# A change to a kernel

A Trainium2 kernel in Tile. Each change is traced through the code before it is run; then its result is given, and at the end why.

## The inputs

From the reference program:

~~~python
kernel_name = 'mk_conv_preact_d4_conv_nchw96_d9a9c3'
~~~

The reference program's inputs, by name, type and shape:

~~~text
x: float32 [4, 96, 128, 128]
L0_conv_in_proj_w: float32 [192, 96]
L0_conv_conv_w: float32 [96, 1, 3, 3]
L0_conv_conv_b: float32 [96]
L0_conv_x_proj_w: float32 [2, 8, 96]
L0_conv_dt_proj_w: float32 [2, 96, 6]
L0_conv_dt_proj_b: float32 [2, 96]
L0_conv_A_logs: float32 [192, 1]
L0_conv_Ds: float32 [192]
L0_conv_out_norm_w: float32 [96]
L0_conv_out_norm_b: float32 [96]
L0_conv_out_proj_w: float32 [96, 96]
L0_conv_scale_w: float32 [1, 96, 1, 1]
L1_conv_conv0_w: float32 [32, 32, 3, 3]
L1_conv_conv0_b: float32 [32]
L1_conv_conv05_w: float32 [64, 64, 1, 1]
L1_conv_conv05_b: float32 [64]
L1_conv_conv1_w: float32 [64, 64, 1, 1]
L1_conv_conv1_b: float32 [64]
L1_conv_conv2_w: float32 [96, 96, 3, 3]
L1_conv_conv2_b: float32 [96]
L1_conv_alpha_w1: float32 [8, 32]
L1_conv_alpha_b1: float32 [8]
L1_conv_alpha_w2: float32 [1, 8]
L1_conv_alpha_b2: float32 [1]
L1_conv_gfreq_w1: float32 [8, 32]
L1_conv_gfreq_b1: float32 [8]
L1_conv_gfreq_w2: float32 [128, 8]
L1_conv_gfreq_b2: float32 [128]
L1_conv_gsp_w1: float32 [8, 32]
L1_conv_gsp_b1: float32 [8]
L1_conv_gsp_w2: float32 [64, 8]
L1_conv_gsp_b2: float32 [64]
L1_conv_gfft_w1: float32 [8, 32]
L1_conv_gfft_b1: float32 [8]
L1_conv_gfft_w2: float32 [128, 8]
L1_conv_gfft_b2: float32 [128]
L2_conv_weight: float32 [96, 96, 3, 3]
L2_conv_bias: float32 [96]
L2_conv_offset_w: float32 [18, 96, 3, 3]
L2_conv_offset_b: float32 [18]
L2_conv_mask_w: float32 [9, 96, 3, 3]
L2_conv_mask_b: float32 [9]
L3_conv_ln_w: float32 [96]
L3_conv_ln_b: float32 [96]
L3_conv_in_w: float32 [4, 384, 96]
L3_conv_conv_w: float32 [4, 192, 4]
L3_conv_conv_b: float32 [4, 192]
L3_conv_xp_w: float32 [4, 38, 192]
L3_conv_dt_w: float32 [4, 192, 6]
L3_conv_dt_b: float32 [4, 192]
L3_conv_A_log: float32 [4, 192, 16]
L3_conv_Dp: float32 [4, 192]
L3_conv_out_w: float32 [4, 96, 192]
~~~

## The kernel

This version passes the check below. Parts that the changes do not touch are left out, as marked.

~~~python
from contextlib import ExitStack
from types import SimpleNamespace
import numpy as np
import concourse.bass as bass
import concourse.tile as tile
from concourse import mybir
from concourse._compat import with_exitstack
F32 = mybir.dt.float32
F32R = mybir.dt.float32r
I32 = mybir.dt.int32
AF = mybir.ActivationFunctionType
ALU = mybir.AluOpType
AX = mybir.AxisListType
PSUM = bass.MemoryType.PSUM
DRAM = bass.MemoryType.DRAM
C, H, W = 96, 128, 128
L = H * W
CH = 512
NCH = L // CH
PAD = 4
HW = 64
LQ = HW * HW
DS = 16
R6 = 6
NG = 12
MAGIC = 12582912.0
EXP_LN = "natural_log_exp_and_others"
def lanes(ap, n):
    return ap.unsqueeze(2).to_broadcast([ap.shape[0], ap.shape[1], n])
def image(ap):
    return ap.rearrange("c (h w) -> c h w", w=W)
class Net:
    def __init__(self, tc, a):
        self.tc, self.nc, self.a = tc, tc.nc, a
    def load(self, pool, src, shape, name, bufs=None):
        t = pool.tile(shape, F32, name=name, tag=name, bufs=bufs)
        self.nc.sync.dma_start(out=t, in_=src)
        return t
    def constants(self, pool):
        a = self.a
        self.ident = self.load(pool, a["k_ident"], [128, 128], "ident")
        self.gavg = self.load(pool, a["k_gavg"], [C, C], "gavg")
        self.cavg = self.load(pool, a["k_cavg"], [C, C], "cavg")
        self.ones = self.load(pool, a["k_ones"], [C, C], "ones")
        self.eps = pool.tile([128, 1], F32, name="eps")
        self.nc.vector.memset(self.eps, 1e-5)
    def stats_tile(self, pool):
        return pool.tile([C, NCH, 6], F32, name="stats", tag="stats", bufs=2)
    def group_norm(self, stats, pool, psum, tag):
        nc = self.nc
        mv = pool.tile([C, 2], F32, name="gn_mv", tag="gn_mv", bufs=2)
        nc.vector.bn_aggr(mv, stats.rearrange("c n s -> c (n s)"))
        pg = psum.tile([C, CH], F32, name="gn_p", tag=tag)
        nc.tensor.matmul(out=pg[:, 0:1], lhsT=self.gavg, rhs=mv[:, 0:1], start=True, stop=True)
        d = pool.tile([C, 4], F32, name="gn_d", tag="gn_d", bufs=2)
# ... lines 56 to 59 left out
        pv = psum.tile([C, CH], F32, name="gn_p", tag=tag)
        nc.tensor.matmul(out=pv[:, 0:1], lhsT=self.gavg, rhs=d[:, 3:4], start=True, stop=True)
        s = pool.tile([C, 4], F32, name="gn_s", tag="gn_s", bufs=2)
        nc.scalar.activation(s[:, 2:3], pv[:, 0:1], AF.Sqrt, bias=self.eps[:C], scale=1.0)
        nc.vector.reciprocal(s[:, 0:1], s[:, 2:3])
        nc.vector.tensor_mul(s[:, 3:4], d[:, 0:1], s[:, 0:1])
        nc.vector.tensor_scalar_mul(s[:, 1:2], s[:, 3:4], -1.0)
        return s[:, 0:1], s[:, 1:2], mv[:, 0:1]
    def normalise(self, dst, src, scale, shift):
        nc = self.nc
        step = 2048
        for i in range(L // step):
            s = slice(i * step, (i + 1) * step)
            if i % 2:
                nc.scalar.activation(dst[:, s], src[:, s], AF.Identity, bias=shift, scale=scale)
            else:
                nc.vector.tensor_scalar(dst[:, s], src[:, s], scale, shift, ALU.mult, ALU.add)
    def conv9(self, ps, wt, src, r0, nr=CH // W):
        p3 = ps.rearrange("m (r w) -> m r w", w=W)
        taps = [(0, 0)] + [(y, x) for y in (-1, 0, 1) for x in (-1, 0, 1) if (y, x) != (0, 0)]
        for n, (y, x) in enumerate(taps):
            ra, rb = max(r0, -y), min(r0 + nr, H - y)
            ca, cb = max(0, -x), min(W, W - x)
            self.nc.tensor.matmul(
                out=p3[:, ra - r0 : rb - r0, ca:cb],
# ... lines 85 to 88 left out
            )
    def softplus(self, out, tmp, ps, bias):
        nc = self.nc
        nc.scalar.activation(tmp, ps, AF.Abs, bias=bias, scale=1.0)
        nc.scalar.activation(tmp, tmp, AF.Exp, scale=-1.0)
        nc.scalar.activation(tmp, tmp, AF.Ln, bias=1.0, scale=1.0)
        nc.vector.tensor_scalar(out, ps, bias, 0.0, ALU.add, ALU.max)
        nc.gpsimd.tensor_tensor(out, out, tmp, ALU.add)
    def channel_norm(self, y, pool, psum, tag):
        nc = self.nc
        pm = psum.tile([C, CH], F32, name="cn_m", tag=tag)
        nc.tensor.matmul(out=pm, lhsT=self.cavg, rhs=y, start=True, stop=True)
        yc = pool.tile([C, CH], F32, name="cn_y", tag="cn_y")
        nc.vector.tensor_tensor(yc, y, pm, ALU.subtract)
        sq = pool.tile([C, CH], F32, name="cn_s", tag="cn_s")
        nc.scalar.activation(sq, yc, AF.Square)
        pv = psum.tile([C, CH], F32, name="cn_v", tag=tag)
        nc.tensor.matmul(out=pv, lhsT=self.cavg, rhs=sq, start=True, stop=True)
        nc.scalar.activation(sq, pv, AF.Ln, bias=self.eps[:C], scale=1.0)
        nc.scalar.activation(sq, sq, AF.Exp, scale=-0.5)
        nc.gpsimd.tensor_tensor(yc, yc, sq, ALU.mult)
        return yc
    def new_image(self, pool):
        return pool.tile([C, L + PAD], F32, name="img", tag="img")
    def layer0(self, xin):
        tc, nc, a = self.tc, self.nc, self.a
        xn = self.new_image(self.img)
        sz_d = self.dram.tile([C, L], F32, name="sz_d", tag="sz_d")
# ... lines 117 to 122 left out
        with ExitStack() as es:
            scratch = es.enter_context(tc.tile_pool(name="l0x", bufs=1))
            wp = es.enter_context(tc.tile_pool(name="l0w", bufs=1))
            ps = es.enter_context(tc.tile_pool(name="l0p", bufs=2, space=PSUM))
# ... lines 127 to 131 left out
            xpd = wp.tile([R6, 2, C], F32, name="l0_xpd")
            nc.sync.dma_start(out=xpd, in_=a["L0_conv_x_proj_w"][:, 0:R6, :].rearrange("k r c -> r k c"))
            wc = wp.tile([C, 9, C], F32, name="l0_wc")
# ... lines 135 to 138 left out
            negA = wp.tile([C, 2], F32, name="l0_A")
            nc.scalar.activation(negA, v[:, 3:5], AF.Exp)
            nc.vector.tensor_scalar_mul(negA, negA, -1.0)
            dsum = wp.tile([C, 1], F32, name="l0_D")
            nc.vector.tensor_add(dsum, v[:, 5:6], v[:, 6:7])
            wd = wp.tile([C, 2, C], F32, name="l0_wd")
            wbc = wp.tile([C, 4, C], F32, name="l0_wbc")
            for k in range(2):
                pw = ps.tile([C, CH], F32, name="l0_pw", tag="a")
# ... lines 148 to 157 left out
            with tc.tile_pool(name="l0a", bufs=2) as wa:
                for g in range(8):
                    sz = wa.tile([C, 4, CH], F32, name="l0_sz", tag="sz")
                    for j in range(4):
                        t = 4 * g + j
                        s = slice(t * CH, (t + 1) * CH)
                        pc = ps.tile([C, CH], F32, name="l0_pc", tag="a")
                        self.conv9(pc, wc, xn3, 4 * t)
                        nc.scalar.activation(u[:, s], pc, AF.Silu, bias=v[:, 0:1], scale=1.0)
                        pz = ps.tile([C, CH], F32, name="l0_pz", tag="b")
# ... lines 168 to 174 left out
            with tc.tile_pool(name="l0b", bufs=2) as wb:
                nc.scalar.preload_act_table_set(EXP_LN)
                for k in range(2):
                    prev = None
                    for n in range(NCH):
# ... lines 180 to 182 left out
                        pd = ps.tile([C, CH], F32, name="l0_pd", tag="a")
                        nc.tensor.matmul(out=pd, lhsT=wd[:, k, :], rhs=uc, start=True, stop=True)
                        pB = ps.tile([C, CH], F32, name="l0_pB", tag="b")
                        nc.tensor.matmul(out=pB, lhsT=wbc[:, 2 * k, :], rhs=uc, start=True, stop=True)
                        pC = ps.tile([C, CH], F32, name="l0_pC", tag="c")
                        nc.tensor.matmul(out=pC, lhsT=wbc[:, 2 * k + 1, :], rhs=uc, start=True, stop=True)
                        dl = wb.tile([C, CH], F32, name="l0_dl", tag="dl")
                        tmp = wb.tile([C, CH], F32, name="l0_tmp", tag="tmp")
                        self.softplus(dl, tmp, pd, v[:, 1 + k : 2 + k])
                        dA = wb.tile([C, CH], F32, name="l0_dA", tag="dA")
                        nc.scalar.activation(dA, dl, AF.Exp, scale=negA[:, k : k + 1])
                        du = wb.tile([C, CH], F32, name="l0_du", tag="du")
                        nc.gpsimd.tensor_tensor(du, dl, uc, ALU.mult)
                        nc.vector.tensor_tensor(du, du, pB, ALU.mult)
                        h = wb.tile([C, CH], F32, name="l0_h", tag="h")
# ... lines 198 to 208 left out
                        prev = wb.tile([C, 1], F32, name="l0_e", tag="edge")
# ... lines 210 to 222 left out
                        po = ps.tile([C, CH], F32, name="l0_po", tag="a")
# ... lines 224 to 227 left out
    def layer1(self, x, stats):
        tc, nc, a = self.tc, self.nc, self.a
        mix_d = [self.dram.tile([4, 32, L], F32, name=f"mix{i}", tag=f"mix{i}") for i in range(2)]
        cat_d = self.dram.tile([C, L], F32, name="cat_d", tag="cat_d")
        st1 = self.stats_tile(self.small)
        with ExitStack() as es:
            scratch = es.enter_context(tc.tile_pool(name="l1x", bufs=1))
            wp = es.enter_context(tc.tile_pool(name="l1w", bufs=1))
            w0 = self.load(wp, a["l1_c0T"], [32, 9, 32], "l1_c0")
            wmix = wp.tile([C, 128], F32, name="l1_mix")
# ... lines 238 to 241 left out
            mixb = wp.tile([128, 128], F32, name="l1_mixb")
# ... lines 243 to 247 left out
            ab2 = wp.tile([128, 1], F32, name="l1_ab2")
# ... lines 249 to 254 left out
            g1 = wp.tile([128, 256], F32, name="l1_g1")
            g2 = wp.tile([128, 256], F32, name="l1_g2")
            xn = self.new_image(scratch)
            with tc.tile_pool(name="l1p", bufs=2, space=PSUM) as ps, tc.tile_pool(
                name="l1a", bufs=2
            ) as wa:
                scale, shift, mean = self.group_norm(stats, self.small, ps, "a")
                self.normalise(xn, x, scale, shift)
                gap = wp.tile([C, 1], F32, name="l1_gap")
                nc.vector.tensor_scalar(gap, mean, scale, shift, ALU.mult, ALU.add)
                def hidden(p0, c0, j):
                    ph = ps.tile([128, CH], F32, name="l1_ph", tag="a")
                    nc.tensor.matmul(
                        out=ph[:8, 0:1], lhsT=m1[p0 : p0 + 32, c0 : c0 + 8], rhs=gap[p0 : p0 + 32, :],
                        start=True, stop=True,
                    )
                    hd = wp.tile([8, 1], F32, name=f"l1_h{j}")
                    nc.scalar.activation(hd, ph[:8, 0:1], AF.Relu, bias=b1[:, j : j + 1], scale=1.0)
                    return hd
                def gates(p0, j, o2, n):
                    hd = hidden(p0, 0, j)
                    pg = ps.tile([128, CH], F32, name="l1_pg", tag="a")
                    nc.tensor.matmul(out=pg[:1, :n], lhsT=hd, rhs=m2[:, o2 : o2 + n], start=True, stop=True)
                    row = wp.tile([1, n], F32, name=f"l1_row{j}")
                    nc.vector.tensor_tensor(row, pg[:1, :n], b2[:, o2 : o2 + n], ALU.add)
                    return row
                row = gates(0, 0, 0, 64)
                pq = ps.tile([128, CH], F32, name="l1_pq", tag="b")
                nc.tensor.matmul(out=pq[:32, :32], lhsT=row[:, 32:64], rhs=row[:, 0:32], start=True, stop=True)
                gt = wp.tile([C, 128], F32, name="l1_gt")
# ... lines 285 to 288 left out
                for j, p0 in ((1, 32), (2, 64)):
                    row = gates(p0, j, 64 + 128 * (j - 1), 128)
                    pq = ps.tile([128, CH], F32, name="l1_pq", tag="b")
# ... lines 292 to 303 left out
                hb = wp.tile([8, 128], F32, name="l1_hb")
                nc.vector.tensor_copy(hb, hd.to_broadcast([8, 128]))
                pa = ps.tile([128, CH], F32, name="l1_pa", tag="a")
                nc.tensor.matmul(out=pa[:, 0:1], lhsT=hb, rhs=m2[:, 320:321], start=True, stop=True)
                ph = wp.tile([128, 6], F32, name="l1_phase")
# ... lines 309 to 312 left out
                rn = wp.tile([128, 2], F32, name="l1_rn")
# ... lines 314 to 320 left out
                ev = wp.tile([128, 2, 128], F32, name="l1_ev")
                for j in range(2):
                    nc.vector.tensor_scalar_mul(ev[:, j, :], evec, ph[:, 4 + j : 5 + j])
                pG = ps.tile([128, CH], F32, name="l1_pG", tag="b")
# ... lines 325 to 330 left out
                for g in range(8):
                    cols = slice(g * 2048, (g + 1) * 2048)
                    for i, p0 in enumerate((32, 64)):
                        mx = wa.tile([128, 4, CH], F32, name="l1_mx", tag=f"mx{i}")
                        for j in range(4):
                            t = 4 * g + j
                            pm = ps.tile([128, CH], F32, name="l1_pm", tag="a")
# ... lines 338 to 349 left out
                    c0 = wa.tile([32, 4, CH], F32, name="l1_c0o", tag="c0")
                    for j in range(4):
                        t = 4 * g + j
                        pc = ps.tile([128, CH], F32, name="l1_pc", tag="b")
# ... lines 354 to 360 left out
            with tc.tile_pool(name="l1q", bufs=2, space=PSUM) as ps, tc.tile_pool(
# ... lines 362 to 372 left out
            with tc.tile_pool(name="l1r", bufs=4, space=PSUM) as ps:
                for t in range(NCH):
                    s = slice(t * CH, (t + 1) * CH)
                    pc = ps.tile([C, CH], F32, name="l1_p2", tag="a")
# ... lines 377 to 382 left out
    def spectra(self, mix, dst, real, rs, fd, bias, ps, wt):
# ... lines 384 to 388 left out
        NB = 4
        for ob in range(32 // NB):
            im = wt.tile([128, 4, NB, W], F32, name="sp_in", tag="in")
            for q in range(4):
                nc.sync.dma_start(out=im[:, q], in_=m4[:, q, ob * NB : (ob + 1) * NB, :])
            res = wt.tile([128, NB, W], F32, name="sp_out", tag="out")
            for n in range(NB):
                o = ob * NB + n
                pA = ps.tile([128, 2, 256], F32, name="sp_a", tag="a")
# ... lines 398 to 400 left out
                tA = wt.tile([128, 2, 256], F32, name="sp_ta", tag="ta")
                nc.vector.tensor_copy(tA, pA)
                pB = ps.tile([128, 2, 256], F32, name="sp_b", tag="b")
# ... lines 404 to 410 left out
                tB = wt.tile([128, 2, 128], F32, name="sp_tb", tag="tb")
# ... lines 412 to 416 left out
                pC = ps.tile([128, CH], F32, name="sp_c", tag="c")
                nc.tensor.matmul(out=pC[:nk, :256], lhsT=tB[:, 0, :nk], rhs=r1, start=True, stop=False)
                nc.tensor.matmul(out=pC[:nk, :256], lhsT=tB[:, 1, :nk], rhs=r2, start=False, stop=True)
                tC = wt.tile([128, 256], F32, name="sp_tc", tag="tc")
                nc.vector.tensor_copy(tC[:nk, :], pC[:nk, :256])
                pD = ps.tile([128, CH], F32, name="sp_d", tag="d")
# ... lines 423 to 429 left out
                else:
                    nc.tensor.matmul(out=pD[:, :256], lhsT=tC[:, 0:128], rhs=r1, start=True, stop=False)
                    nc.tensor.matmul(out=pD[:, :256], lhsT=tC[:, 128:256], rhs=r2, start=False, stop=True)
                    sq = wt.tile([128, 256], F32, name="sp_sq", tag="sq")
# ... lines 434 to 437 left out
    def layer2(self, x, stats):
        tc, nc, a = self.tc, self.nc, self.a
        quad_d = self.dram.tile([(H - 1) * W, 4 * C], F32, name="quad_d", tag="quad_d")
        x_d = self.dram.tile([C, L], F32, name="x_d", tag="x_d")
        st1 = self.stats_tile(self.small)
        RB = 32
        K9 = RB * 9
        with ExitStack() as es:
            wp = es.enter_context(tc.tile_pool(name="l2w", bufs=1))
# ... lines 447 to 451 left out
            by = wp.tile([128, H * 9], F32, name="l2_by")
            nc.sync.dma_start(out=by, in_=a["k_by"].partition_broadcast(128))
            idx = wp.tile([128, H * 9], I32, name="l2_idx")
            w4 = wp.tile([128, H * 9, 4], F32, name="l2_w4")
            with tc.tile_pool(name="l2p", bufs=2, space=PSUM) as ps, tc.tile_pool(
                name="l2a", bufs=1
            ) as wa:
# ... lines 459 to 462 left out
                GR = 4
                q4 = quad_d.rearrange("(y x) e -> x y e", x=W)
                for y0 in range(0, H - 1, GR):
                    nr = min(GR, H - 1 - y0)
                    qt = wa.tile([128, GR, 4 * C], F32, name="l2_qt", tag="qt", bufs=2)
                    for r in range(nr + 1):
                        pt = ps.tile([128, 2, C], F32, name="l2_pt", tag="b")
# ... lines 470 to 479 left out
                for blk in range(H // RB):
                    off = wa.tile([128, RB, 41], F32, name="l2_off", tag="off")
                    for t in range(RB // 4):
                        r0 = blk * RB + 4 * t
                        po = ps.tile([128, CH], F32, name="l2_po", tag="a")
                        self.conv9(po[:41, :], woff, xn3, r0)
                        ot = wa.tile([41, CH], F32, name="l2_ot", tag="ot", bufs=2)
# ... lines 487 to 492 left out
                        pt = ps.tile([128, 4, 41], F32, name="l2_pu", tag="c")
# ... lines 494 to 500 left out
                    for ax in range(2):
                        def tmp(nm):
                            return wa.tile([128, K9], F32, name=f"l2_{nm}{ax}", tag=f"{nm}{ax}")
# ... lines 504 to 534 left out
            with tc.tile_pool(name="l2q", bufs=2, space=PSUM) as ps, tc.tile_pool(
                name="l2b", bufs=2
            ) as wb:
                for g in range(H // 4):
                    sT = wb.tile([C, 9, 4, W], F32, name="l2_sT", tag="sT", bufs=2)
                    for r in range(4):
                        row = 4 * g + r
                        gt = wb.tile([128, 9, 4 * C], F32, name="l2_g", tag="g", bufs=3)
# ... lines 543 to 556 left out
                        sm = wb.tile([128, 9, C], F32, name="l2_sm", tag="sm")
                        nc.vector.tensor_tensor(sm, gt[:, :, 0:C], gt[:, :, C : 2 * C], ALU.add)
                        for kb in range(3):
                            pt = ps.tile([C, 3, W], F32, name="l2_pt2", tag="t")
# ... lines 561 to 564 left out
                    pc = ps.tile([C, CH], F32, name="l2_pc", tag="o")
# ... lines 566 to 574 left out
    def layer3_head(self, x, stats):
        tc, nc = self.tc, self.nc
        m_d = self.dram.tile([C, L], F32, name="m_d", tag="m_d")
        with tc.tile_pool(name="l3hp", bufs=2, space=PSUM) as ps, tc.tile_pool(
            name="l3h", bufs=1
        ) as wh:
# ... lines 581 to 584 left out
            cc = wh.tile([C, C], F32, name="l3_cc", tag="cc")
            nc.vector.tensor_copy(cc, xn[:, mid : mid + 1].to_broadcast([C, C]))
            cs = wh.tile([C, 2], F32, name="l3_cs", tag="cs")
            nc.scalar.activation(cs[:, 0:1], xn[:, mid : mid + 1], AF.Square)
            pn = ps.tile([C, CH], F32, name="l3_pn", tag="a")
            nc.tensor.matmul(out=pn[:, 0:1], lhsT=self.ones, rhs=cs[:, 0:1], start=True, stop=True)
            nc.scalar.activation(cs[:, 1:2], pn[:, 0:1], AF.Sqrt)
            for g in range(8):
                for j in range(4):
                    t = 4 * g + j
                    s = slice(t * CH, (t + 1) * CH)
                    sq = wh.tile([C, CH], F32, name="l3_sq", tag="sq", bufs=2)
                    nc.scalar.activation(sq, xn[:, s], AF.Square)
                    pn = ps.tile([C, CH], F32, name="l3_pn", tag="a")
                    nc.tensor.matmul(out=pn, lhsT=self.ones, rhs=sq, start=True, stop=True)
                    pd = ps.tile([C, CH], F32, name="l3_pd", tag="b")
                    nc.tensor.matmul(out=pd, lhsT=cc, rhs=xn[:, s], start=True, stop=True)
                    nc.scalar.activation(sq, pn, AF.Sqrt)
                    nc.vector.tensor_scalar(sq, sq, cs[:, 1:2], 1e-6, ALU.mult, ALU.add)
                    nc.vector.tensor_scalar_mul(sq, sq, 0.7)
                    nc.vector.tensor_tensor(sq, pd, sq, ALU.is_ge)
                    nc.gpsimd.tensor_tensor(xn[:, s], xn[:, s], sq, ALU.mult)
                c = slice(g * 2048, (g + 1) * 2048)
                nc.sync.dma_start(out=m_d[:, c], in_=xn[:, c])
        return m_d
    def transform2(self, src, mat, ps, wt, done):
        nc = self.nc
        s3 = src.rearrange("c (h w) -> h c w", w=W)
        for cb in range(C // 4):
            cs = slice(4 * cb, 4 * cb + 4)
            xt = wt.tile([128, 4, W], F32, name="t2_in", tag="in", bufs=3)
            nc.sync.dma_start(out=xt, in_=s3[:, cs, :])
            p1 = ps.tile([128, 4, 128], F32, name="t2_p1", tag="a")
            for j in range(4):
                nc.tensor.matmul(out=p1[:, j, :], lhsT=xt[:, j, :], rhs=mat, start=True, stop=True)
            t1 = wt.tile([128, 4, 128], F32, name="t2_t1", tag="mid")
            nc.scalar.copy(t1, p1)
            p2 = ps.tile([128, 4, 128], F32, name="t2_p2", tag="b")
            for j in range(4):
                nc.tensor.matmul(out=p2[:, j, :], lhsT=t1[:, j, :], rhs=mat, start=True, stop=True)
            done(cs, p2)
    def layer3(self, m_d, x_d, out):
        tc, nc, a = self.tc, self.nc, self.a
        xd_d = self.dram.tile([C, L], F32, name="xd_d", tag="xd_d")
        yd_d = self.dram.tile([C, L], F32, name="yd_d", tag="yd_d")
        with ExitStack() as es:
            wp = es.enter_context(tc.tile_pool(name="l3w", bufs=1))
            dct = self.load(wp, a["k_dct"], [128, 128], "k_dct")
            dctT = self.load(wp, a["k_dctT"], [128, 128], "k_dctT")
            self.pick2 = wp.tile([128, 32, 2, 64], F32R, name="pick2")
            for q in range(2):
                nc.vector.tensor_tensor(
                    self.pick2[:, :, q, :],
                    lanes(self.ident[:, 32 * q : 32 * q + 32], 64),
                    lanes(self.ident[:, 64 + 32 * q : 96 + 32 * q], 64),
                    ALU.add,
                )
            with tc.tile_pool(name="l3dp", bufs=2, space=PSUM) as ps, tc.tile_pool(
                name="l3d", bufs=2
            ) as wt:
                def put(cs, p2):
                    o = wt.tile([128, 4, W], F32, name="l3_xo", tag="out")
                    nc.vector.tensor_copy(o, p2)
                    nc.gpsimd.dma_start(
                        out=xd_d.rearrange("c (h w) -> h c w", w=W)[:, cs, :], in_=o
                    )
                self.transform2(m_d, dctT, ps, wt, put)
            with tc.tile_pool(name="l3q", bufs=2) as wq, tc.tile_pool(
                name="l3p", bufs=2, space=PSUM
            ) as ps, tc.tile_pool(name="l3b", bufs=2) as wb:
                self.lnv = self.load(wq, a["l3_ln"], [C, 2], "l3_ln", 1)
                nc.scalar.preload_act_table_set(EXP_LN)
                tiles = [(qh, t) for qh in range(2) for t in range(LQ // CH)]
                parts = [SimpleNamespace(xd_d=xd_d, yd_d=yd_d) for _ in tiles]
                heads = [self.pair_head(at, T, wq, wb, ps) for at, T in zip(tiles, parts)]
                for _ in heads[0]:
                    pass
                for i, at in enumerate(tiles):
                    ahead = heads[i + 1] if i + 1 < len(tiles) else iter(())
                    self.pair_scans(at, parts[i], wb, ps, ahead)
            with tc.tile_pool(name="l3ip", bufs=2, space=PSUM) as ps, tc.tile_pool(
                name="l3i", bufs=2
            ) as wt:
                x3 = x_d.rearrange("c (h w) -> h c w", w=W)
                o3 = out.rearrange("c (h w) -> h c w", w=W)
                def put_out(cs, p2):
                    xr = wt.tile([128, 4, W], F32, name="l3_xr", tag="res", bufs=3)
                    nc.sync.dma_start(out=xr, in_=x3[:, cs, :])
                    nc.vector.tensor_tensor(xr, xr, p2, ALU.add)
                    nc.gpsimd.dma_start(out=o3[:, cs, :], in_=xr)
                self.transform2(yd_d, dct, ps, wt, put_out)
    PARTS = (
        ((0, 0, 128, 0),),
# ... lines 678 to 680 left out
    def inner_parts(self, j):
        for q, p, n, ch in self.PARTS[j]:
            while n:
                m, c = divmod(ch, C)
                k = min(n, C - c)
                yield q, p, k, m, c
                p, n, ch = p + k, n - k, ch + k
    def scan_constants(self, pool):
        nc, a = self.nc, self.a
        self.al = pool.tile([128, 2, 3, DS], F32, name="l3_al")
        self.vec = pool.tile([128, 2, 3, 3], F32, name="l3_vec")
        for qh in range(2):
            for j in range(3):
                for q, p, n, m, c in self.inner_parts(j):
                    nc.sync.dma_start(
                        out=self.vec[p : p + n, qh, j, :], in_=a["l3_vec"][c : c + n, 2 * qh + q, m, :]
                    )
                    for i in range(0, n, 8):
                        g = (m * C + c + i) // 8
                        nc.sync.dma_start(
                            out=self.al[p + i : p + i + 8, qh, j, :],
                            in_=a["l3_Alog"][2 * qh + q][:, g].rearrange("(e s) -> e s", s=DS),
                        )
        al = self.al.rearrange("p h j s -> p (h j s)")
        nc.scalar.activation(al, al, AF.Exp)
        nc.vector.tensor_scalar_mul(al, al, -1.0)
        self.pick = pool.tile([128, 64], F32R, name="pick")
        nc.vector.tensor_tensor(self.pick, self.ident[:, 0:64], self.ident[:, 64:128], ALU.add)
    def picked(self, j, n, s):
        r = n * DS + s
        if j == 1:
            return self.pick2[:, r].rearrange("k q c -> k (q c)")
        r += 32 * (j // 2)
        return self.pick[:, r : r + 1].to_broadcast([128, 128])
    def pair_weights(self, qh, wq):
        nc, a = self.nc, self.a
        win = wq.tile([C, 2, 4 * C], F32, name="l3_win", tag="win")
        wc = wq.tile([C, 2, 4, 2 * C], F32, name="l3_wc", tag="wc")
        xp = wq.tile([128, 3, 38], F32, name="l3_xp", tag="xp")
        wo = wq.tile([128, 3, C], F32, name="l3_wo", tag="wo")
        wdt = wq.tile([2 * R6, 3, 128], F32, name="l3_wdt", tag="wdt")
        nc.gpsimd.memset(wdt, 0.0)
        for q in range(2):
            nc.sync.dma_start(out=win[:, q, :], in_=a["l3_winT"][2 * qh + q])
            nc.sync.dma_start(
                out=wc[:, q], in_=a["l3_cwT"][2 * qh + q].unsqueeze(0).to_broadcast([C, 4, 2 * C])
            )
        for j in range(3):
            for q, p, n, m, c in self.inner_parts(j):
                nc.sync.dma_start(out=xp[p : p + n, j, :], in_=a["l3_xpT"][2 * qh + q][c : c + n, m, :])
                nc.sync.dma_start(out=wo[p : p + n, j, :], in_=a["l3_woT"][2 * qh + q][c : c + n, m, :])
            for q, p, n, ch in self.PARTS[j]:
                nc.sync.dma_start(
                    out=wdt[R6 * q : R6 * q + R6, j, p : p + n], in_=a["l3_dtT"][2 * qh + q][:, ch : ch + n]
                )
        for q in range(2):
            nc.vector.tensor_tensor(
                wc[:, q], wc[:, q], win[:, q, 0 : 2 * C].unsqueeze(1).to_broadcast([C, 4, 2 * C]), ALU.mult
            )
        wbc = wq.tile([128, 3, 2, 2, 32], F32, name="l3_wbc", tag="wbc")
        wxd = wq.tile([128, 3, 2, R6], F32, name="l3_wxd", tag="wxd")
        wD = wq.tile([128, 3, 128], F32, name="l3_wD", tag="wD")
        nc.gpsimd.memset(wbc, 0.0)
        nc.gpsimd.memset(wxd, 0.0)
        for j in range(3):
            for q, p, n, _ in self.PARTS[j]:
                nc.vector.tensor_copy(
                    wbc[p : p + n, j, :, q, :],
                    xp[p : p + n, j, R6:].unsqueeze(1).to_broadcast([n, 2, 32]),
                )
                nc.vector.tensor_copy(wxd[p : p + n, j, q, :], xp[p : p + n, j, 0:R6])
            nc.vector.tensor_scalar_mul(wD[:, j, :], self.ident, self.vec[:, qh, j, 2:3])
        return win, wc, wbc, wxd, wdt, wD, wo
    def pair_head(self, at, T, wq, wb, ps):
        tc, nc = self.tc, self.nc
        qh, t = at
        lnv = self.lnv
        if t == 0:
            self.wts = self.pair_weights(qh, wq)
            self.last = None
        T.wts = win, wc, wbc, wxd, wdt, wD, wo = self.wts
        T.px = slice(qh * HW * W + t * 2 * CH, qh * HW * W + (t + 1) * 2 * CH)
        xc = T.xc = wb.tile([C, 2 * CH], F32, name="l3_xc", tag="xc", bufs=3)
        nc.sync.dma_start(out=xc, in_=T.xd_d[:, T.px])
        xq = wb.tile([C, 2, CH + 3], F32, name="l3_xq", tag="xq")
        if self.last is None:
            nc.vector.memset(xq[:, :, 0:3], 0.0)
        else:
            nc.vector.tensor_copy(xq[:, :, 0:3], self.last[:, :, CH : CH + 3])
        self.last = xq
        for i in range(2):
            n = self.channel_norm(xc[:, i * CH : (i + 1) * CH], wb, ps, "a")
            for q in range(2):
                nc.vector.tensor_scalar(
                    xq[:, q, 3 + 256 * i : 3 + 256 * (i + 1)].rearrange("c (r w) -> c r w", w=HW),
                    n.rearrange("c (r w) -> c r w", w=W)[:, :, q * HW : (q + 1) * HW],
                    lnv[:, 0:1], lnv[:, 1:2], ALU.mult, ALU.add,
                )
            yield
        us = T.us = wb.tile([128, 6, CH], F32, name="l3_us", tag="us")
        for j in range(3):
            pu = ps.tile([128, CH], F32, name="l3_pu", tag="a")
            for q, p, n, ch in self.PARTS[j]:
                for k in range(4):
                    nc.tensor.matmul(
                        out=pu[p : p + n, :], lhsT=wc[:, q, k, ch : ch + n],
                        rhs=xq[:, q, k : k + CH], start=k == 0, stop=k == 3,
                    )
            nc.scalar.activation(
                us[:, j, :], pu, AF.Identity, bias=self.vec[:, qh, j, 0:1], scale=1.0
            )
            pz = ps.tile([128, CH], F32, name="l3_pz", tag="a")
            for q, p, n, ch in self.PARTS[j]:
                nc.tensor.matmul(
                    out=pz[p : p + n, :], lhsT=win[:, q, 2 * C + ch : 2 * C + ch + n],
                    rhs=xq[:, q, 3 : 3 + CH], start=True, stop=True,
                )
            nc.scalar.copy(us[:, 3 + j, :], pz)
            yield
        flat = us.rearrange("p j f -> p (j f)")
        silu = nc.scalar.activation(flat, flat, AF.Silu)
        with tc.issue_after(silu.ins), tc.high_priority():
            nc.scalar.preload_act_table_set(EXP_LN)
        yield
        pt = ps.tile([128, CH], F32, name="l3_pt", tag="a")
        for j in range(3):
            nc.tensor.matmul(
                out=pt[: 2 * R6, :], lhsT=wxd[:, j].rearrange("p q r -> p (q r)"), rhs=us[:, j, :],
                start=j == 0, stop=j == 2,
            )
        dt = wb.tile([2 * R6, CH], F32, name="l3_dt", tag="dt")
        nc.scalar.copy(dt, pt[: 2 * R6, :])
        pb = ps.tile([128, CH], F32, name="l3_pb", tag="a")
        for j in range(3):
            nc.tensor.matmul(
                out=pb, lhsT=wbc[:, j].rearrange("p d q r -> p (d q r)"), rhs=us[:, j, :],
                start=j == 0, stop=j == 2,
            )
        bc = T.bc = wb.tile([128, CH], F32R, name="l3_bc", tag="bc")
        nc.scalar.copy(bc, pb)
        nc.vector.tensor_tensor(
            bc[64:128, :], pb[64:128, :], bc[64:128, :].bitcast(F32), ALU.subtract
        )
        yield
        dl = T.dl = wb.tile([128, 3, CH], F32, name="l3_dl", tag="dl")
        du = T.du = wb.tile([128, 3, CH], F32, name="l3_du", tag="du")
        for j in range(3):
            pd = ps.tile([128, CH], F32, name="l3_pd", tag="a")
            nc.tensor.matmul(out=pd, lhsT=wdt[:, j, :], rhs=dt, start=True, stop=True)
            self.softplus(dl[:, j, :], du[:, j, :], pd, self.vec[:, qh, j, 1:2])
            nc.gpsimd.tensor_tensor(du[:, j, :], dl[:, j, :], us[:, j, :], ALU.mult)
            yield
    def pair_scans(self, at, T, wb, ps, ahead):
        nc = self.nc
        qh, t = at
        win, wc, wbc, wxd, wdt, wD, wo = T.wts
        us, bc, dl, du, xc = T.us, T.bc, T.dl, T.du, T.xc
        if t == 0:
            self.carry = wb.tile([128, 3, DS], F32, name="l3_carry", tag="carry")
            nc.vector.memset(self.carry, 0.0)
        cin = self.carry
        carry = self.carry = wb.tile([128, 3, DS], F32, name="l3_carry", tag="carry")
        yz = wb.tile([128, 3, CH], F32, name="l3_yz", tag="yz")
        NS = 4
        for j in range(3):
            py = ps.tile([128, CH], F32, name="l3_py", tag="y", bufs=1)
            nc.tensor.matmul(out=py, lhsT=wD[:, j, :], rhs=us[:, j, :], start=True, stop=False)
            for s0 in range(0, DS, NS):
                h = wb.tile([128, NS, CH], F32, name="l3_h", tag="h", bufs=3)
                for s in range(s0, s0 + NS):
                    pB = ps.tile([128, CH], F32, name="l3_pB", tag="B", bufs=2)
                    nc.tensor.matmul(out=pB, lhsT=self.picked(j, 0, s), rhs=bc, start=True, stop=True)
                    pC = ps.tile([128, CH], F32, name="l3_pC", tag="C", bufs=1)
                    nc.tensor.matmul(out=pC, lhsT=self.picked(j, 1, s), rhs=bc, start=True, stop=True)
                    dA = ps.tile([128, CH], F32, name="l3_dA", tag="dA", bufs=2)
                    nc.scalar.activation(dA, dl[:, j, :], AF.Exp, scale=self.al[:, qh, j, s : s + 1])
                    cs = wb.tile([128, CH], F32, name="l3_cs", tag="cs", bufs=3)
                    nc.scalar.copy(cs, pC)
                    dB = wb.tile([128, CH], F32, name="l3_dB", tag="dB", bufs=3)
                    nc.vector.tensor_tensor(dB, du[:, j, :], pB, ALU.mult)
                    hs = h[:, s - s0, :]
                    nc.vector.tensor_tensor_scan(hs, dA, dB, cin[:, j, s : s + 1], ALU.mult, ALU.add)
                    hc = wb.tile([128, CH], F32, name="l3_hc", tag="hc", bufs=3)
                    nc.gpsimd.tensor_tensor(hc, hs, cs, ALU.mult)
                    nc.tensor.matmul(out=py, lhsT=self.ident, rhs=hc, start=False, stop=s == DS - 1)
                nc.scalar.copy(carry[:, j, s0 : s0 + NS].unsqueeze(2), h[:, :, CH - 1 : CH])
                next(ahead, None)
            nc.vector.tensor_tensor(yz[:, j, :], us[:, 3 + j, :], py, ALU.mult)
        x3 = xc.rearrange("c (h w) -> c h w", w=W)
        for q in range(2):
            po = ps.tile([128, CH], F32, name="l3_po", tag="a")
            mine = [(j, p, n) for j in range(3) for g, p, n, _ in self.PARTS[j] if g == q]
            for i, (j, p, n) in enumerate(mine):
                nc.tensor.matmul(
                    out=po[:C, :], lhsT=wo[p : p + n, j, :], rhs=yz[p : p + n, j, :],
                    start=i == 0, stop=i == 1,
                )
            dst = x3[:, :, q * HW : (q + 1) * HW]
            nc.vector.tensor_tensor(
                dst, dst, po[:C, :].rearrange("c (h w) -> c h w", w=HW), ALU.add
            )
        nc.sync.dma_start(out=T.yd_d[:, T.px], in_=xc)
        for _ in ahead:
            pass
@with_exitstack
def kernel_body(ctx: ExitStack, tc: tile.TileContext, a: dict, out: bass.AP):
    net = Net(tc, a)
    x_all = a["x"].rearrange("b c h w -> b c (h w)")
    o_all = out.rearrange("b c h w -> b c (h w)")
    const = ctx.enter_context(tc.tile_pool(name="const", bufs=1))
    net.small = ctx.enter_context(tc.tile_pool(name="small", bufs=1))
    net.dram = ctx.enter_context(tc.tile_pool(name="dram", bufs=2, space=DRAM))
    net.constants(const)
    net.scan_constants(const)
    for b in range(x_all.shape[0]):
        with tc.tile_pool(name="imgs", bufs=1) as net.img:
            x, st = net.layer0(x_all[b])
            st = net.layer1(x, st)
            st, x_d = net.layer2(x, st)
            m_d = net.layer3_head(x, st)
        net.layer3(m_d, x_d, o_all[b])
def eigenvectors(N):
    s = np.zeros(N, dtype=np.float64)
    s[1] = 1.0
    s[N - 1] = 1.0
    idx = (np.arange(N)[:, None] - np.arange(N)[None, :]) % N
    S = s[idx] + np.diag(np.fft.fft(s).real)
    r = N // 2
    even = 1 - N % 2
    P = np.zeros((N, N))
# ... lines 911 to 920 left out
    CS = P @ S @ P.T
# ... lines 922 to 928 left out
    E = np.zeros((N, N + 1))
    SS2 = np.hstack([SS2, np.zeros((N, 1))])
    E[:, 0 : N + 1 : 2] = SC2
    E[:, 1:N:2] = SS2
    return np.delete(E, N - 1, axis=1).astype(np.float32)
def shape_constants():
    f = np.float32
# ... lines 936 to 951 left out
    M = np.cos(np.pi * (2 * n[None, :] + 1) * n[:, None] / 256) * np.sqrt(2.0 / 128)
# ... lines 953 to 965 left out
def laid_out(i):
    f = np.float32
    T = np.transpose
# ... lines 969 to 1000 left out
    for at, s in ((0, 0), (9, 1)):
# ... lines 1002 to 1020 left out
def build(nc, arrays, shape):
    aps = {
        n: nc.dram_tensor(f"in_{n}", v.shape, mybir.dt.from_np(v.dtype), kind="ExternalInput").ap()
        for n, v in arrays.items()
    }
    out = nc.dram_tensor("out_0_dram", shape, F32, kind="ExternalOutput").ap()
    with tile.TileContext(nc) as tc:
        kernel_body(tc, aps, out)
def kernel(**inputs):
    import concourse.bacc as _bacc
    from concourse.bass_utils import run_bass_kernel_spmd as _run
    arrays = {**laid_out({k: np.asarray(v) for k, v in inputs.items()}), **shape_constants()}
    arrays = {k: np.ascontiguousarray(v) for k, v in arrays.items()}
    nc = _bacc.Bacc("TRN2", target_bir_lowering=False, num_devices=1)
    build(nc, arrays, inputs["x"].shape)
    r = _run(nc, [{f"in_{n}": v for n, v in arrays.items()}], core_ids=[0])
    return r.results[0]["out_0_dram"]
~~~

## The check

Each version is built for the chip and then run in the instruction-level simulator with its race detector on. The run must end, and the outputs must be finite and agree with the reference within bounds. A version can fail by a data race, a semaphore race, a deadlock, NaN or inf, wrong values, a read of memory that it has not written, or a refusal by the build. The simulator fills memory that was never written with NaN and refuses most reads of bytes that still belong to an earlier tile. Tile gives a tile its slot at its first write; tiles of one tag take their slots in the order in which the code first writes them, while other ready work may be reordered; a deadlock over slots is found when the kernel is built. The race detector takes semaphore waits and drains, with what follows from them, as order. Queue order serves between TensorE's matmuls and transposes, except in the row-tile case below; on another engine it does not order a compute instruction's write after an earlier compute instruction's read, whatever the distance. It also counts as data races, when nothing orders them, two engines on one PSUM bank and 32-partition quadrant, reads included; two matmuls from different row tiles of one tiling mode into one bank and quadrant; and two Pool instructions in which different Q7 cores both read or both write the same 16 partitions, the cores being counted from each operand's start partition. A wait on an engine's compute instruction covers its earlier compute instructions. Most reads of SBUF or PSUM bytes last written under another tensor's name are refused, padding included.

## Change 1, to the kernel above

~~~diff
--- before.py
+++ after.py
@@ -29,6 +29,27 @@
     return ap.unsqueeze(2).to_broadcast([ap.shape[0], ap.shape[1], n])
 def image(ap):
     return ap.rearrange("c (h w) -> c h w", w=W)
+class InOrder:
+    def __init__(self, tc, engine):
+        self.tc, self.engine, self.last = tc, engine, None
+    def __getattr__(self, name):
+        op = getattr(self.engine, name)
+        def issue(*args, **kw):
+            ins = op(*args, **kw).ins
+            if self.last is not None:
+                self.tc.add_manual_dep(
+                    ins, self.last.name,
+                    mybir.DependencyInfo(mybir.DependencyClass.NoSync, mybir.DependencyReason.DATA),
+                    reason="program order",
+                )
+            self.last = ins
+        return issue
+class InOrderEngines:
+    def __init__(self, tc):
+        nc = tc.nc
+        self.sync = nc.sync
+        self.tensor, self.vector = InOrder(tc, nc.tensor), InOrder(tc, nc.vector)
+        self.scalar, self.gpsimd = InOrder(tc, nc.scalar), InOrder(tc, nc.gpsimd)
 class Net:
     def __init__(self, tc, a):
         self.tc, self.nc, self.a = tc, tc.nc, a
@@ -654,14 +675,9 @@
             ) as ps, tc.tile_pool(name="l3b", bufs=2) as wb:
                 self.lnv = self.load(wq, a["l3_ln"], [C, 2], "l3_ln", 1)
                 nc.scalar.preload_act_table_set(EXP_LN)
-                tiles = [(qh, t) for qh in range(2) for t in range(LQ // CH)]
-                parts = [SimpleNamespace(xd_d=xd_d, yd_d=yd_d) for _ in tiles]
-                heads = [self.pair_head(at, T, wq, wb, ps) for at, T in zip(tiles, parts)]
-                for _ in heads[0]:
-                    pass
-                for i, at in enumerate(tiles):
-                    ahead = heads[i + 1] if i + 1 < len(tiles) else iter(())
-                    self.pair_scans(at, parts[i], wb, ps, ahead)
+                self.nc = InOrderEngines(tc)
+                self.pair_scans(xd_d, yd_d, wq, wb, ps)
+                self.nc = nc
             with tc.tile_pool(name="l3ip", bufs=2, space=PSUM) as ps, tc.tile_pool(
                 name="l3i", bufs=2
             ) as wt:
@@ -752,7 +768,7 @@
             nc.vector.tensor_scalar_mul(wD[:, j, :], self.ident, self.vec[:, qh, j, 2:3])
         return win, wc, wbc, wxd, wdt, wD, wo
     def pair_head(self, at, T, wq, wb, ps):
-        tc, nc = self.tc, self.nc
+        nc = self.nc
         qh, t = at
         lnv = self.lnv
         if t == 0:
@@ -768,15 +784,31 @@
         else:
             nc.vector.tensor_copy(xq[:, :, 0:3], self.last[:, :, CH : CH + 3])
         self.last = xq
+        yield
         for i in range(2):
-            n = self.channel_norm(xc[:, i * CH : (i + 1) * CH], wb, ps, "a")
+            y = xc[:, i * CH : (i + 1) * CH]
+            pm = ps.tile([C, CH], F32, name="cn_m", tag="a")
+            nc.tensor.matmul(out=pm, lhsT=self.cavg, rhs=y, start=True, stop=True)
+            yield
+            yc = wb.tile([C, CH], F32, name="cn_y", tag="cn_y")
+            nc.vector.tensor_tensor(yc, y, pm, ALU.subtract)
+            sq = wb.tile([C, CH], F32, name="cn_s", tag="cn_s")
+            nc.scalar.activation(sq, yc, AF.Square)
+            yield
+            pv = ps.tile([C, CH], F32, name="cn_v", tag="a")
+            nc.tensor.matmul(out=pv, lhsT=self.cavg, rhs=sq, start=True, stop=True)
+            yield
+            nc.scalar.activation(sq, pv, AF.Ln, bias=self.eps[:C], scale=1.0)
+            nc.scalar.activation(sq, sq, AF.Exp, scale=-0.5)
+            nc.gpsimd.tensor_tensor(yc, yc, sq, ALU.mult)
+            yield
             for q in range(2):
                 nc.vector.tensor_scalar(
                     xq[:, q, 3 + 256 * i : 3 + 256 * (i + 1)].rearrange("c (r w) -> c r w", w=HW),
-                    n.rearrange("c (r w) -> c r w", w=W)[:, :, q * HW : (q + 1) * HW],
+                    yc.rearrange("c (r w) -> c r w", w=W)[:, :, q * HW : (q + 1) * HW],
                     lnv[:, 0:1], lnv[:, 1:2], ALU.mult, ALU.add,
                 )
-            yield
+        yield
         us = T.us = wb.tile([128, 6, CH], F32, name="l3_us", tag="us")
         for j in range(3):
             pu = ps.tile([128, CH], F32, name="l3_pu", tag="a")
@@ -786,6 +818,7 @@
                         out=pu[p : p + n, :], lhsT=wc[:, q, k, ch : ch + n],
                         rhs=xq[:, q, k : k + CH], start=k == 0, stop=k == 3,
                     )
+                    yield
             nc.scalar.activation(
                 us[:, j, :], pu, AF.Identity, bias=self.vec[:, qh, j, 0:1], scale=1.0
             )
@@ -795,12 +828,11 @@
                     out=pz[p : p + n, :], lhsT=win[:, q, 2 * C + ch : 2 * C + ch + n],
                     rhs=xq[:, q, 3 : 3 + CH], start=True, stop=True,
                 )
+                yield
             nc.scalar.copy(us[:, 3 + j, :], pz)
-            yield
         flat = us.rearrange("p j f -> p (j f)")
-        silu = nc.scalar.activation(flat, flat, AF.Silu)
-        with tc.issue_after(silu.ins), tc.high_priority():
-            nc.scalar.preload_act_table_set(EXP_LN)
+        nc.scalar.activation(flat, flat, AF.Silu)
+        nc.scalar.preload_act_table_set(EXP_LN)
         yield
         pt = ps.tile([128, CH], F32, name="l3_pt", tag="a")
         for j in range(3):
@@ -808,6 +840,7 @@
                 out=pt[: 2 * R6, :], lhsT=wxd[:, j].rearrange("p q r -> p (q r)"), rhs=us[:, j, :],
                 start=j == 0, stop=j == 2,
             )
+            yield
         dt = wb.tile([2 * R6, CH], F32, name="l3_dt", tag="dt")
         nc.scalar.copy(dt, pt[: 2 * R6, :])
         pb = ps.tile([128, CH], F32, name="l3_pb", tag="a")
@@ -816,72 +849,115 @@
                 out=pb, lhsT=wbc[:, j].rearrange("p d q r -> p (d q r)"), rhs=us[:, j, :],
                 start=j == 0, stop=j == 2,
             )
+            yield
         bc = T.bc = wb.tile([128, CH], F32R, name="l3_bc", tag="bc")
         nc.scalar.copy(bc, pb)
+        yield
         nc.vector.tensor_tensor(
             bc[64:128, :], pb[64:128, :], bc[64:128, :].bitcast(F32), ALU.subtract
         )
-        yield
         dl = T.dl = wb.tile([128, 3, CH], F32, name="l3_dl", tag="dl")
         du = T.du = wb.tile([128, 3, CH], F32, name="l3_du", tag="du")
         for j in range(3):
             pd = ps.tile([128, CH], F32, name="l3_pd", tag="a")
             nc.tensor.matmul(out=pd, lhsT=wdt[:, j, :], rhs=dt, start=True, stop=True)
+            yield
             self.softplus(dl[:, j, :], du[:, j, :], pd, self.vec[:, qh, j, 1:2])
             nc.gpsimd.tensor_tensor(du[:, j, :], dl[:, j, :], us[:, j, :], ALU.mult)
             yield
-    def pair_scans(self, at, T, wb, ps, ahead):
+    def pair_tail(self, T, j, py, wb, ps):
         nc = self.nc
-        qh, t = at
-        win, wc, wbc, wxd, wdt, wD, wo = T.wts
-        us, bc, dl, du, xc = T.us, T.bc, T.dl, T.du, T.xc
-        if t == 0:
-            self.carry = wb.tile([128, 3, DS], F32, name="l3_carry", tag="carry")
-            nc.vector.memset(self.carry, 0.0)
-        cin = self.carry
-        carry = self.carry = wb.tile([128, 3, DS], F32, name="l3_carry", tag="carry")
-        yz = wb.tile([128, 3, CH], F32, name="l3_yz", tag="yz")
-        NS = 4
-        for j in range(3):
-            py = ps.tile([128, CH], F32, name="l3_py", tag="y", bufs=1)
-            nc.tensor.matmul(out=py, lhsT=wD[:, j, :], rhs=us[:, j, :], start=True, stop=False)
-            for s0 in range(0, DS, NS):
-                h = wb.tile([128, NS, CH], F32, name="l3_h", tag="h", bufs=3)
-                for s in range(s0, s0 + NS):
-                    pB = ps.tile([128, CH], F32, name="l3_pB", tag="B", bufs=2)
-                    nc.tensor.matmul(out=pB, lhsT=self.picked(j, 0, s), rhs=bc, start=True, stop=True)
-                    pC = ps.tile([128, CH], F32, name="l3_pC", tag="C", bufs=1)
-                    nc.tensor.matmul(out=pC, lhsT=self.picked(j, 1, s), rhs=bc, start=True, stop=True)
-                    dA = ps.tile([128, CH], F32, name="l3_dA", tag="dA", bufs=2)
-                    nc.scalar.activation(dA, dl[:, j, :], AF.Exp, scale=self.al[:, qh, j, s : s + 1])
-                    cs = wb.tile([128, CH], F32, name="l3_cs", tag="cs", bufs=3)
-                    nc.scalar.copy(cs, pC)
-                    dB = wb.tile([128, CH], F32, name="l3_dB", tag="dB", bufs=3)
-                    nc.vector.tensor_tensor(dB, du[:, j, :], pB, ALU.mult)
-                    hs = h[:, s - s0, :]
-                    nc.vector.tensor_tensor_scan(hs, dA, dB, cin[:, j, s : s + 1], ALU.mult, ALU.add)
-                    hc = wb.tile([128, CH], F32, name="l3_hc", tag="hc", bufs=3)
-                    nc.gpsimd.tensor_tensor(hc, hs, cs, ALU.mult)
-                    nc.tensor.matmul(out=py, lhsT=self.ident, rhs=hc, start=False, stop=s == DS - 1)
-                nc.scalar.copy(carry[:, j, s0 : s0 + NS].unsqueeze(2), h[:, :, CH - 1 : CH])
-                next(ahead, None)
-            nc.vector.tensor_tensor(yz[:, j, :], us[:, 3 + j, :], py, ALU.mult)
-        x3 = xc.rearrange("c (h w) -> c h w", w=W)
+        if j == 0:
+            T.yz = wb.tile([128, 3, CH], F32, name="l3_yz", tag="yz")
+        nc.vector.tensor_tensor(T.yz[:, j, :], T.us[:, 3 + j, :], py, ALU.mult)
+        if j < 2:
+            return
+        wo = T.wts[-1]
+        yield
         for q in range(2):
             po = ps.tile([128, CH], F32, name="l3_po", tag="a")
             mine = [(j, p, n) for j in range(3) for g, p, n, _ in self.PARTS[j] if g == q]
             for i, (j, p, n) in enumerate(mine):
                 nc.tensor.matmul(
-                    out=po[:C, :], lhsT=wo[p : p + n, j, :], rhs=yz[p : p + n, j, :],
+                    out=po[:C, :], lhsT=wo[p : p + n, j, :], rhs=T.yz[p : p + n, j, :],
                     start=i == 0, stop=i == 1,
                 )
-            dst = x3[:, :, q * HW : (q + 1) * HW]
+                yield
+            dst = T.xc.rearrange("c (h w) -> c h w", w=W)[:, :, q * HW : (q + 1) * HW]
             nc.vector.tensor_tensor(
                 dst, dst, po[:C, :].rearrange("c (h w) -> c h w", w=HW), ALU.add
             )
-        nc.sync.dma_start(out=T.yd_d[:, T.px], in_=xc)
-        for _ in ahead:
-            pass
+        nc.sync.dma_start(out=T.yd_d[:, T.px], in_=T.xc)
+    def pair_scans(self, xd_d, yd_d, wq, wb, ps):
+        nc = self.nc
+        NS, LAG = 4, 4
+        tiles = [(qh, t) for qh in range(2) for t in range(LQ // CH)]
+        parts = [SimpleNamespace(xd_d=xd_d, yd_d=yd_d) for _ in tiles]
+        heads = [self.pair_head(at, T, wq, wb, ps) for at, T in zip(tiles, parts)]
+        heads.append(iter(()))
+        states = [(i, j, s) for i in range(len(tiles)) for j in range(3) for s in range(DS)]
+        tails = []
+        live = {}
+        def first(n):
+            i, j, s = states[n]
+            (qh, t), T = tiles[i], parts[i]
+            if j == 0 and s == 0:
+                for _ in heads[i]:
+                    pass
+                if t == 0:
+                    self.carry = wb.tile([128, 3, DS], F32, name="l3_carry", tag="carry", bufs=4)
+                    nc.vector.memset(self.carry, 0.0)
+                T.cin = self.carry
+                T.cout = self.carry = wb.tile([128, 3, DS], F32, name="l3_carry", tag="carry", bufs=4)
+            pB = ps.tile([128, CH], F32, name="l3_pB", tag="B", bufs=2)
+            nc.tensor.matmul(out=pB, lhsT=self.picked(j, 0, s), rhs=T.bc, start=True, stop=True)
+            pC = ps.tile([128, CH], F32, name="l3_pC", tag="C", bufs=1)
+            nc.tensor.matmul(out=pC, lhsT=self.picked(j, 1, s), rhs=T.bc, start=True, stop=True)
+            dA = ps.tile([128, CH], F32, name="l3_dA", tag="dA", bufs=2)
+            nc.scalar.activation(dA, T.dl[:, j, :], AF.Exp, scale=self.al[:, qh, j, s : s + 1])
+            cs = wb.tile([128, CH], F32, name="l3_cs", tag="cs", bufs=3)
+            nc.scalar.copy(cs, pC)
+            dB = wb.tile([128, CH], F32, name="l3_dB", tag="dB", bufs=3)
+            nc.vector.tensor_tensor(dB, T.du[:, j, :], pB, ALU.mult)
+            live[n] = dA, dB, cs
+        def second(n):
+            i, j, s = states[n]
+            T = parts[i]
+            dA, dB, cs = live[n]
+            if s % NS == 0:
+                T.h = wb.tile([128, NS, CH], F32, name="l3_h", tag="h", bufs=3)
+            hs = T.h[:, s % NS, :]
+            nc.vector.tensor_tensor_scan(hs, dA, dB, T.cin[:, j, s : s + 1], ALU.mult, ALU.add)
+            hc = wb.tile([128, CH], F32, name="l3_hc", tag="hc", bufs=LAG + 1)
+            nc.gpsimd.tensor_tensor(hc, hs, cs, ALU.mult)
+            if s % NS == NS - 1:
+                nc.scalar.copy(T.cout[:, j, s + 1 - NS : s + 1].unsqueeze(2), T.h[:, :, CH - 1 : CH])
+            live[n] = hc
+        def third(n):
+            i, j, s = states[n]
+            T = parts[i]
+            hc = live.pop(n)
+            if s == 0:
+                T.py = ps.tile([128, CH], F32, name="l3_py", tag="y", bufs=1)
+                nc.tensor.matmul(out=T.py, lhsT=T.wts[5][:, j, :], rhs=T.us[:, j, :], start=True, stop=False)
+            nc.tensor.matmul(out=T.py, lhsT=self.ident, rhs=hc, start=False, stop=s == DS - 1)
+            if s == DS - 1:
+                tails.append(self.pair_tail(T, j, T.py, wb, ps))
+        for n in range(len(states) + LAG):
+            if n < len(states):
+                first(n)
+            if 1 <= n <= len(states):
+                second(n - 1)
+            if n >= LAG:
+                third(n - LAG)
+            if tails:
+                if next(tails[0], self) is self:
+                    tails.pop(0)
+            else:
+                next(heads[min(n, len(states) - 1) // (3 * DS) + 1], None)
+        for tail in tails:
+            for _ in tail:
+                pass
 @with_exitstack
 def kernel_body(ctx: ExitStack, tc: tile.TileContext, a: dict, out: bass.AP):
     net = Net(tc, a)
~~~

### Trace

1. Hunks in order.
- New classes `InOrder` and `InOrderEngines`: tensor, vector, scalar and gpsimd calls are chained by NoSync edges. `sync` is left plain.
- `layer3`: the tile loop becomes one `pair_scans(xd_d, yd_d, ...)` call with `self.nc` swapped before and restored after.
- `pair_head`: `channel_norm` is written inline, more yields are added, and the preload follows the Silu without `issue_after` and `high_priority`. Tags are xc, xq, a, cn_y, cn_s, us, dt, bc, dl and du.
- `pair_tail`: tags yz and a, and the store to `yd_d`.
- `pair_scans`: three stages `first`, `second`, `third` with LAG 4. Tags are B (2), C (1), dA (2), cs (3), dB (3), h (3), hc (5), carry (4) and y (1).

2. Wrapper. `__getattr__` is reached only for missing names, so `tc`, `engine` and `last` resolve normally. `issue` returns None. Does anyone use a return value? The only former user was `silu.ins`, and it is gone. `softplus`, `pair_weights` and `picked` use none. Each op must have `.ins`: activation shows it in the old code. For `preload_act_table_set` no printed line shows the return value, so this stays a small unknown. The argument order (new instruction, name of the older one) makes each instruction follow the last.

3. Does a chain on each engine close a cycle? Data edges point backwards in program order. Slot edges are the danger: if a slot's last reader is written after the first write that wants the slot, the chain can lock. Each tag is walked below.

4. First trips. n=0: `first(0)` drains head 0, memsets a carry and names another, then writes pB0, pC0, dA0, cs0, dB0. Head 1 steps. n=1: `first(1)`, then `second(0)` scans dA0. n=2: `first(2)` wants dA0's slot (bufs 2), and scan 0 was written at n=1. pB2 wants pB0, read by dB0 at n=0. pC2 wants pC1, copied at n=1. cs3 wants cs0, read at n=1. dB3 wants dB0, read at n=1. All readers are earlier.

5. hc: `second(5)` at n=6 wants hc0's slot (bufs 5). Its reader is `third(0)` at n=4. That is earlier. h: the fourth group, first written at n=13, wants group 0, whose carry copy is at n=4 and whose last Pool read is there too. It closes.

6. py has one bank. `third(15)` at n=19 ends group j=0 and appends a tail. In that same trip `next(tails[0], self)` issues the yz product, which reads py. `third(16)` at n=20 then starts the next py. Could an older tail stand in front? The j=2 tail is appended at trip 48i+3 and takes six calls, to 48i+8. The j=0 tail comes at 48i+19. The front tail is therefore always the new one, and `tails.pop(0)` clears it.

7. Tag a, two banks, shared by head and tail. The tail allocates two `po` tiles at trips 48i+3 to +8. Does the head hold one then? Head i+1 steps at 48i (load and xq), +1 (pm matmul), +2 (subtract and square), then pauses. pm has been read, so nothing is held. po0 is read by its add before po1's matmul. Inside the head one tile is open at a time: the last pb read is written before pd's matmul, and pu before pz. The drain in `first(48i)` meets an empty `tails`. No cycle.

8. Head progress. The deciding PARTS entries are partly left out, but `stop=i == 1` gives two parts per q, four in all. Yields number 10+20+1+3+3+1+6 = 44 against 48 trips less eight tail trips, 40. The rest is drained by `for _ in heads[i]: pass` before pB. Everything drained reads only head values, not `second(n-1)`. So bc, dl and du are written before `first` reads them.

9. Double-buffered tile data. us of i+1 wants us of i-1, whose last reader is the j=2 tail at 48i+3. The head reaches pu only after that, its steps resuming at 48i+9. xc (3) of i+1 wants i-2, stored by trip 48(i-1)+8. xq of i+1 wants i-1, read by head i. bc, dl and du of i-1 end with `first(48i-1)`. yz of i+1 is first written at 48(i+1)+19, and i-1's reads ended at 48i+8. dt and the norm scratch are read inside one head.

10. Carry. `first(48)` sets T1.cin to tile 0's cout. Its last part is written in `second(47)`, also at n=48, after `first(48)`. The first scan reading it is `second(48)` at n=49. At n=384, t is 0 again: a new memset tile, while tile 7's `T.cin` and `T.cout` are attributes and stay as they were. Four slots cover that. The first write of each follows the earlier one's.

11. Weights. Head 8 sets `self.wts` at n=336 while tile 7 runs. Tile 7 uses its own `T.wts`, and wq has bufs 2. `T.wts[5]` is wD and `[-1]` is wo, by the return order win, wc, wbc, wxd, wdt, wD, wo.

12. Last trips. There are 16·48 = 768 states. n runs to 771. `heads[min(n,767)//48+1]` reaches heads[16], the empty iterator. n=768 runs `second(767)`, and n=771 runs `third(767)`. The final loop finishes the tail, so tile 15 is stored.

13. PSUM. Banks are 2+1+2+1+2 = 8, full as before. By the Trainium skill's PSUM page a start clears bits over one bank and its written quadrants. Groups left open across yields (pu, pt, pb, po, py) are each in their own bank, so no start touches another's sum. In j=1 the parts are different output partition ranges and the printed matmul shapes are unchanged. The scan has one PSUM input (dA) and dB takes one (pB). Pool reads only SBUF.

14. Space. hc adds 4096 bytes and carry 384. The l3b sum is 146224, l3q about 31160, l3w 17408, const and small about 4000: near 198800 of about 212,800. It fits.

15. Activation tables. The preload directly follows Silu on the ACT chain. Later Exp and Ln come after it, and the next Silu is chained too. The ordering that `issue_after` gave is kept for all of ACT.

16. Can the chain weaken a true wait? `sq` Ln then Exp are neighbours on ACT and already have a data edge; a NoSync edge is added to the same pair. Nothing printed shows that it replaces the real one. This is builder behaviour and not a finding.

17. Weighing. No slot wait points forward, values and indices agree, and space holds. The riskiest new access is the next py start into its single bank, closed by the same-trip `next(tails[0], self)`. The remaining doubt is the wrapper's `.ins` on the preload and the merging of edges. The forecast is that the version passes.

Verdict before the run: it passes the check (chance of passing: 80 in 100).

### Result

The version passed the check. It also gave the right result on a Trainium2 chip.

## Why change 1 passed

A near version deadlocked:

~~~text
DeadlockException: Deadlock detected!
Tile l3_xc_22388 (needed by I-22389, InstDMACopy from kernel.py::780) is waiting for a slot of tag 'xc' of pool 'l3b' (bufs=3); all of that tag's slots are held by l3_xc_19882, l3_xc_20746, l3_xc_21568.
Tile l3_carry_21550 (needed by I-21551, InstMemset from kernel.py::38) is waiting for a slot of tag 'carry' of pool 'l3b' (bufs=2); all of that tag's slots are held by l3_carry_19866, l3_carry_20686.
Tile l3_pB_21589 (needed by I-21590, InstMatmult from kernel.py::38) is waiting for a slot of tag 'B' of pool 'l3p' (bufs=2); all of that tag's slots are held by l3_pB_21553, l3_pB_21572.
[cut]
~~~

From that version to this one:

~~~diff
--- before.py
+++ after.py
@@ -906,8 +906,8 @@
                     pass
                 if t == 0:
-                    self.carry = wb.tile([128, 3, DS], F32, name="l3_carry", tag="carry")
+                    self.carry = wb.tile([128, 3, DS], F32, name="l3_carry", tag="carry", bufs=4)
                     nc.vector.memset(self.carry, 0.0)
                 T.cin = self.carry
-                T.cout = self.carry = wb.tile([128, 3, DS], F32, name="l3_carry", tag="carry")
+                T.cout = self.carry = wb.tile([128, 3, DS], F32, name="l3_carry", tag="carry", bufs=4)
             pB = ps.tile([128, CH], F32, name="l3_pB", tag="B", bufs=2)
             nc.tensor.matmul(out=pB, lhsT=self.picked(j, 0, s), rhs=T.bc, start=True, stop=True)
~~~

The change chains every compute instruction on an engine with `add_manual_dep`. A first write that wants a slot must therefore not stand ahead of that slot's last reader on one chain, nor ahead of work that this reader depends on.

The tightest place is the second `t == 0`, at n=384. There `first(384)` issues `nc.vector.memset(self.carry, 0.0)`, and only then does `second(383)` scan with tile 7's `T.cin`, which is tile 6's `cout`.

With two carry slots, the memset wants exactly that slot. The scan that frees it stands behind the memset on the vector chain. The message shows this: `l3_carry_21550 (needed by I-21551, InstMemset`, with both slots held. By the code's order the holders are tiles 6 and 7's `cout`. The `xc` and `pB` waits are likely consequences.

With `bufs=4` the memset takes the slot of tile 4's `cout`, last read by `second(287)` at n=288.

Ordinary `cout` tiles are safe even with two slots. Tile i's is first written in `second(48i+3)` at n=48i+4, after `second(48i-1)` at n=48i. Three slots would also suffice by this count (not run).

The rule comes from the added chains and Tile's slot rule, and the message confirms it. The near version gives no program.

The trace in hindsight. Step 3 states the deciding test, last reader against first write. Steps 4 to 9 apply it correctly; their trips, the 44 yields and the 146224 bytes recount.

Step 10 reaches the real risk, the memset at n=384, but closes it with "Four slots cover that" and names no reader. The missing pair is the memset against `second(383)`; with four slots the reader is `second(287)`. Step 17 calls the `py` start riskiest, not this place.

Step 8 infers the left-out `PARTS` entries from `stop=i == 1`. The result settles the doubts over `.ins` on the preload (step 2) and shows no harm from merged edges (step 16).

To carry over. When a change fixes program order on each engine and staggers a loop into stages, check each tag's first write against the last reader of the slot it takes, including the extra tile allocated at a rare reset such as `t == 0`.
